# First trip's Q/K/V projection moved from the high/low split product to a plain fp32 product, with its waits and clock-keeping matmuls rearranged

A Trainium2 kernel in raw Bass, reviewed for correctness before it was run.

## The reference

~~~python
import numpy as np
import jax
import jax.numpy as jnp
def _softmax(x, axis=-1):
    return jax.nn.softmax(x, axis=axis)
def _gelu(x):
    return jax.nn.gelu(x, approximate=True)
def _silu(x):
    return jax.nn.silu(x)
def _sigmoid(x):
    return jax.nn.sigmoid(x)
def _layernorm(x, axis=-1, eps=1e-05):
    m = jnp.mean(x, axis=axis, keepdims=True)
    v = jnp.var(x, axis=axis, keepdims=True)
    return (x - m) / jnp.sqrt(v + eps)
def _scatter_add(tgt, idx, src, axis=0):
    return tgt.at[idx].add(src)
def _segment_sum(src, seg, n):
    return jax.ops.segment_sum(src, seg, n)
kernel_name = 'mk_decoder_preln_d1_seqx_r8_47845d'
def setup_inputs(seed: int=0):
    np.random.seed(seed)
    _w = jnp.asarray
    def _rec_inputs():
        import jax
        import jax.numpy as jnp
        _rk = jax.random.key(seed)
        x = -7.109e-05 + 0.9999 * jax.random.normal(jax.random.fold_in(_rk, 1), (4, 256, 256), jnp.float32)
        _lenS = 256 - jax.random.randint(jax.random.fold_in(_rk, 7), (4,), 0, max(1, 256 // 4) + 1, jnp.int32)
        _lenS2 = 256 - jax.random.randint(jax.random.fold_in(_rk, 8), (4,), 0, max(1, 256 // 4) + 1, jnp.int32)
        _ctx_512P = jax.random.normal(jax.random.fold_in(_rk, 11), (4, 16, 64), jnp.float32)
        _ctx_512c = jax.random.dirichlet(jax.random.fold_in(_rk, 511), 0.3 * jnp.ones((16,), jnp.float32), (4, 256))
        _ctx_512t = jnp.einsum('bsk,bkd->bsd', _ctx_512c, _ctx_512P)
        _ctx_512t = _ctx_512t * jax.lax.rsqrt(jnp.mean(jnp.square(_ctx_512t)) + 1e-12) * 0.953939
        ctx_512 = 2.81802e-05 + 1.00001 * (_ctx_512t + 0.3 * jax.random.normal(jax.random.fold_in(_rk, 611), (4, 256, 64), jnp.float32))
        return (x, ctx_512)
    x, ctx_512 = _rec_inputs()
    def _L0_attn_setup():
        import math
        import jax, jax.numpy as jnp
        import numpy as np
        EMBED_DIM = 256
        NUM_HEADS = 16
        HEAD_DIM = EMBED_DIM // NUM_HEADS
        CHUNK = 128
        RMS_EPS = 1e-05
        def _build_slopes(n):
            def pow2(n):
                start = 2.0 ** (-2.0 ** (-(math.log2(n) - 3)))
                return [start * start ** i for i in range(n)]
            if math.log2(n).is_integer():
                s = pow2(n)
            else:
                closest = 2 ** math.floor(math.log2(n))
                s = pow2(closest) + pow2(2 * closest)[0::2][:n - closest]
            return jnp.asarray(s, dtype=jnp.float32)
        def _rotary(x_BTHD, offset=0):
            T, D = (x_BTHD.shape[1], x_BTHD.shape[-1])
            freq = (1.0 / 1024.0) ** jnp.linspace(0.0, 1.0, D // 4, dtype=jnp.float32)
            freq = jnp.concatenate([freq, jnp.zeros(D // 4, dtype=jnp.float32)])
            t = jnp.arange(offset, offset + T, dtype=jnp.float32)
            theta = t[:, None] * freq[None, :]
            cos = jnp.cos(theta)[None, :, None, :]
            sin = jnp.sin(theta)[None, :, None, :]
            x1, x2 = jnp.split(x_BTHD.astype(jnp.float32), 2, axis=-1)
            y1 = x1 * cos + x2 * sin
            y2 = -x1 * sin + x2 * cos
            return jnp.concatenate([y1, y2], axis=-1).astype(x_BTHD.dtype)
        def _lightning_attn(q, k, v, slopes):
            B, H, T, D = q.shape
            C = CHUNK
            NC = T // C
            r = jnp.exp(-slopes)
            i = jnp.arange(C, dtype=jnp.float32)
            q_decay = r[:, None] ** (i[None, :] + 1.0)
            k_decay = r[:, None] ** (C - 1.0 - i[None, :])
            diff = i[:, None] - i[None, :]
            mask = diff >= 0
            dmask = jnp.where(mask[None], r[:, None, None] ** jnp.where(mask, diff, 0.0)[None], 0.0)
            r_C = r ** float(C)
            def reshape_chunks(x):
                return x.reshape(B, H, NC, C, D).transpose(2, 0, 1, 3, 4)
            qc, kc, vc = (reshape_chunks(q), reshape_chunks(k), reshape_chunks(v))
            def step(kv, qkv):
                qi, ki, vi = qkv
                inter = jnp.einsum('bhcd,bhde->bhce', qi * q_decay[None, :, :, None], kv)
                scores = jnp.einsum('bhcd,bhsd->bhcs', qi, ki) * dmask[None]
                intra = jnp.einsum('bhcs,bhse->bhce', scores, vi)
                kv_new = r_C[None, :, None, None] * kv + jnp.einsum('bhcd,bhce->bhde', ki * k_decay[None, :, :, None], vi)
                return (kv_new, inter + intra)
            kv0 = jnp.zeros((B, H, D, D), dtype=q.dtype)
            _, out = jax.lax.scan(step, kv0, (qc, kc, vc))
            return out.transpose(1, 2, 0, 3, 4).reshape(B, H, T, D)
        def _rms_norm(x, w):
            var = jnp.mean(jnp.square(x), axis=-1, keepdims=True)
            return x * jax.lax.rsqrt(var + RMS_EPS) * w
        key = jax.random.key(seed)
        ks = jax.random.split(key, 6)
        sc = 1.0 / math.sqrt(EMBED_DIM)
        return {'x': jax.random.normal(ks[0], (4, 512, EMBED_DIM), dtype=jnp.float32), 'Wq': jax.random.normal(ks[1], (EMBED_DIM, EMBED_DIM), dtype=jnp.float32) * sc, 'Wk': jax.random.normal(ks[2], (EMBED_DIM, EMBED_DIM), dtype=jnp.float32) * sc, 'Wv': jax.random.normal(ks[3], (EMBED_DIM, EMBED_DIM), dtype=jnp.float32) * sc, 'Wo': jax.random.normal(ks[4], (EMBED_DIM, EMBED_DIM), dtype=jnp.float32) * sc, 'rms_w': jnp.ones((EMBED_DIM,), dtype=jnp.float32)}
    _L0_attn_all = _L0_attn_setup()
    _L0_attn_in = {k: v for k, v in _L0_attn_all.items() if k in ('Wq', 'Wk', 'Wv', 'Wo', 'rms_w')}
    del _L0_attn_all
    def _L0_xattn_setup():
        import jax, jax.numpy as jnp
        import numpy as np
        EPS = 1e-06
        IMAGE_DIMS = 256
        key = jax.random.key(seed)
        k1, k2, k3 = jax.random.split(key, 3)
        B, I, J, D = (16, 256, 256, 64)
        p = jax.random.normal(k1, (B, I, J), dtype=jnp.float32)
        k_v = jax.random.normal(k2, (B, J, D), dtype=jnp.float32)
        W_k = jax.random.normal(k3, (D, D), dtype=jnp.float32) * (1.0 / np.sqrt(D))
        b_k = jnp.zeros((D,), dtype=jnp.float32)
        ln_gamma = jnp.ones((J,), dtype=jnp.float32)
        ln_beta = jnp.zeros((J,), dtype=jnp.float32)
        return {'p': p, 'k_v': k_v, 'W_k': W_k, 'b_k': b_k, 'ln_gamma': ln_gamma, 'ln_beta': ln_beta}
    _L0_xattn_all = _L0_xattn_setup()
    _L0_xattn_in = {k: v for k, v in _L0_xattn_all.items() if k in ('W_k', 'b_k', 'ln_gamma', 'ln_beta')}
    del _L0_xattn_all
    def _L0_ffn_setup():
        import jax, jax.numpy as jnp
        import numpy as np
        K_TOP = 2
        key = jax.random.key(seed)
        k0, k1, k2 = jax.random.split(key, 3)
        B, S, D, E, F = (4, 256, 256, 8, 256)
        x = jax.random.normal(k0, (B, S, D), dtype=jnp.float32)
        Wr = jax.random.normal(k1, (D, E), dtype=jnp.float32) * 0.02
        We = jax.random.normal(k2, (E, D, F), dtype=jnp.float32) * 0.02
        be = jnp.zeros((E, F), dtype=jnp.float32)
        return {'x': x, 'Wr': Wr, 'We': We, 'be': be}
    _L0_ffn_all = _L0_ffn_setup()
    _L0_ffn_in = {k: v for k, v in _L0_ffn_all.items() if k in ('Wr', 'We', 'be')}
    del _L0_ffn_all
    return {'x': x, 'ctx_512': ctx_512, 'L0_attn_Wq': _L0_attn_in['Wq'], 'L0_attn_Wk': _L0_attn_in['Wk'], 'L0_attn_Wv': _L0_attn_in['Wv'], 'L0_attn_Wo': _L0_attn_in['Wo'], 'L0_attn_rms_w': _L0_attn_in['rms_w'], 'L0_xattn_W_k': _L0_xattn_in['W_k'], 'L0_xattn_b_k': _L0_xattn_in['b_k'], 'L0_xattn_ln_gamma': _L0_xattn_in['ln_gamma'], 'L0_xattn_ln_beta': _L0_xattn_in['ln_beta'], 'L0_ffn_Wr': _L0_ffn_in['Wr'], 'L0_ffn_We': _L0_ffn_in['We'], 'L0_ffn_be': _L0_ffn_in['be']}
def reference(x, ctx_512, L0_attn_Wq, L0_attn_Wk, L0_attn_Wv, L0_attn_Wo, L0_attn_rms_w, L0_xattn_W_k, L0_xattn_b_k, L0_xattn_ln_gamma, L0_xattn_ln_beta, L0_ffn_Wr, L0_ffn_We, L0_ffn_be):
    import jax
    import jax.numpy as jnp
    def _L0_attn_ref(x, Wq, Wk, Wv, Wo, rms_w):
        import math
        import jax, jax.numpy as jnp
        import numpy as np
        EMBED_DIM = 256
        NUM_HEADS = 16
        HEAD_DIM = EMBED_DIM // NUM_HEADS
        CHUNK = 128
        RMS_EPS = 1e-05
        def _build_slopes(n):
            def pow2(n):
                start = 2.0 ** (-2.0 ** (-(math.log2(n) - 3)))
                return [start * start ** i for i in range(n)]
            if math.log2(n).is_integer():
                s = pow2(n)
            else:
                closest = 2 ** math.floor(math.log2(n))
                s = pow2(closest) + pow2(2 * closest)[0::2][:n - closest]
            return jnp.asarray(s, dtype=jnp.float32)
        def _rotary(x_BTHD, offset=0):
            T, D = (x_BTHD.shape[1], x_BTHD.shape[-1])
            freq = (1.0 / 1024.0) ** jnp.linspace(0.0, 1.0, D // 4, dtype=jnp.float32)
            freq = jnp.concatenate([freq, jnp.zeros(D // 4, dtype=jnp.float32)])
            t = jnp.arange(offset, offset + T, dtype=jnp.float32)
            theta = t[:, None] * freq[None, :]
            cos = jnp.cos(theta)[None, :, None, :]
            sin = jnp.sin(theta)[None, :, None, :]
            x1, x2 = jnp.split(x_BTHD.astype(jnp.float32), 2, axis=-1)
            y1 = x1 * cos + x2 * sin
            y2 = -x1 * sin + x2 * cos
            return jnp.concatenate([y1, y2], axis=-1).astype(x_BTHD.dtype)
        def _lightning_attn(q, k, v, slopes):
            B, H, T, D = q.shape
            C = CHUNK
            NC = T // C
            r = jnp.exp(-slopes)
            i = jnp.arange(C, dtype=jnp.float32)
            q_decay = r[:, None] ** (i[None, :] + 1.0)
            k_decay = r[:, None] ** (C - 1.0 - i[None, :])
            diff = i[:, None] - i[None, :]
            mask = diff >= 0
            dmask = jnp.where(mask[None], r[:, None, None] ** jnp.where(mask, diff, 0.0)[None], 0.0)
            r_C = r ** float(C)
            def reshape_chunks(x):
                return x.reshape(B, H, NC, C, D).transpose(2, 0, 1, 3, 4)
            qc, kc, vc = (reshape_chunks(q), reshape_chunks(k), reshape_chunks(v))
            def step(kv, qkv):
                qi, ki, vi = qkv
                inter = jnp.einsum('bhcd,bhde->bhce', qi * q_decay[None, :, :, None], kv)
                scores = jnp.einsum('bhcd,bhsd->bhcs', qi, ki) * dmask[None]
                intra = jnp.einsum('bhcs,bhse->bhce', scores, vi)
                kv_new = r_C[None, :, None, None] * kv + jnp.einsum('bhcd,bhce->bhde', ki * k_decay[None, :, :, None], vi)
                return (kv_new, inter + intra)
            kv0 = jnp.zeros((B, H, D, D), dtype=q.dtype)
            _, out = jax.lax.scan(step, kv0, (qc, kc, vc))
            return out.transpose(1, 2, 0, 3, 4).reshape(B, H, T, D)
        def _rms_norm(x, w):
            var = jnp.mean(jnp.square(x), axis=-1, keepdims=True)
            return x * jax.lax.rsqrt(var + RMS_EPS) * w
        B, T, E = x.shape
        H, D = (NUM_HEADS, HEAD_DIM)
        q = (x @ Wq).reshape(B, T, H, D)
        k = (x @ Wk).reshape(B, T, H, D)
        v = (x @ Wv).reshape(B, T, H, D)
        q = _rotary(q)
        k = _rotary(k)
        q, k, v = (t.transpose(0, 2, 1, 3) for t in (q, k, v))
        slopes = _build_slopes(H)
        attn = _lightning_attn(q, k, v, slopes)
        attn = attn.transpose(0, 2, 1, 3).reshape(B, T, E)
        attn = _rms_norm(attn, rms_w)
        return attn @ Wo
    def _L0_xattn_ref(p, k_v, W_k, b_k, ln_gamma, ln_beta):
        import jax, jax.numpy as jnp
        import numpy as np
        EPS = 1e-06
        IMAGE_DIMS = 256
        kv = k_v @ W_k.T + b_k
        out = jnp.einsum('bij,bjd->bid', p, kv)
        scale = IMAGE_DIMS ** (-0.5)
        sim = jnp.einsum('bid,bjd->bij', out, kv) * scale
        mu = jnp.mean(sim, axis=-1, keepdims=True)
        var = jnp.var(sim, axis=-1, keepdims=True)
        sim = (sim - mu) * jax.lax.rsqrt(var + EPS) * ln_gamma + ln_beta
        attn = jax.nn.softmax(sim, axis=-1)
        return attn
    def _L0_ffn_ref(x, Wr, We, be):
        import jax, jax.numpy as jnp
        import numpy as np
        K_TOP = 2
        logits = jnp.einsum('bsd,de->bse', x, Wr)
        w, sel = jax.lax.top_k(logits, K_TOP)
        w = jax.nn.softmax(w, axis=-1)
        E = We.shape[0]
        gate = jnp.einsum('bsk,bske->bse', w, jax.nn.one_hot(sel, E, dtype=w.dtype))
        out = jnp.zeros(x.shape[:2] + (We.shape[2],), dtype=x.dtype)
        for e in range(E):
            out = out + gate[..., e:e + 1] * (jnp.einsum('bsd,df->bsf', x, We[e]) + be[e])
        return out
    x = x + _L0_attn_ref(_layernorm(x, axis=-1), L0_attn_Wq, L0_attn_Wk, L0_attn_Wv, L0_attn_Wo, L0_attn_rms_w)
    x = x + _L0_xattn_ref(_layernorm(x, axis=-1), ctx_512, L0_xattn_W_k, L0_xattn_b_k, L0_xattn_ln_gamma, L0_xattn_ln_beta)
    x = x + _L0_ffn_ref(_layernorm(x, axis=-1), L0_ffn_Wr, L0_ffn_We, L0_ffn_be)
    return x
_drawn_inputs = setup_inputs
def setup_inputs(seed=0):
    import zlib
    import numpy as np
    out = dict(_drawn_inputs(seed))
    spreads = {'L0_attn_rms_w': (1.0, 0.2),
     'L0_xattn_b_k': (0.0, 0.8),
     'L0_xattn_ln_gamma': (1.0, 0.6),
     'L0_xattn_ln_beta': (0.0, 0.8),
     'L0_ffn_be': (0.0, 0.1)}
    factors = {'ctx_512': 5.503, 'L0_xattn_W_k': 8.0}
    for name, (base, spread) in spreads.items():
        noise = np.random.default_rng([zlib.crc32(name.encode()), seed]).standard_normal(out[name].shape)
        drawn = base * np.exp(spread * noise) if base else spread * noise
        out[name] = jnp.asarray(drawn.astype(out[name].dtype))
    for name, factor in factors.items():
        out[name] = (out[name] * factor).astype(out[name].dtype)
    return out
~~~

## The kernel before

This version passed the check below.

Parts that the change does not touch are left out, as marked.

~~~python
from contextlib import ExitStack
import numpy as np
import concourse.bass as bass
from concourse import mybir
F32 = mybir.dt.float32
F32R = mybir.dt.float32r
U32 = mybir.dt.uint32
ALU = mybir.AluOpType
ACT = mybir.ActivationFunctionType
AX_X = mybir.AxisListType.X
P = 128
B, T, D = 4, 256, 256
TILES = T // P
KC = D // P
H, DH = 16, 16
GROUPS = H * DH // P
PAIRS = 4
QUADS = H // 4
ROT = DH // 4
DC = 64
E, TOP = 8, 2
UNITS = TILES * E // 2
EARLY = 6
LN_EPS, RMS_EPS, SIM_EPS = 1e-5, 1e-5, 1e-6
SIM_SCALE = T ** -0.5
FRONT_STEPS, BACK_STEPS = 2, 16
C_IDENT = 0
C_COS = C_IDENT + P
C_SIN = C_COS + TILES * ROT
C_KDEC = C_SIN + TILES * 2 * ROT
C_QDEC = C_KDEC + H
C_PICK = C_QDEC + GROUPS * P
C_BLOCK = C_PICK + 4
C_IOTA = C_BLOCK + P
C_ALL = C_IOTA + E
def shape_constants():
# ... lines 37 to 57 left out
    decay = np.where(diff[:, None, :] >= 0, r[None, :, None] ** np.maximum(diff, 0)[:, None, :], 0.0)
    return c, decay.astype(f).reshape(P, H * P)
class Count:
    def __init__(self, each):
# ... lines 62 to 64 left out
    def tick(self):
        self.n += 1
        return 1
    def now(self):
        return self.i * self.each + self.n
def decoder_layer(nc, x, ctx, wq, wk, wv, wo, rms_w, w_k, b_k, ln_gamma, ln_beta, wr, we, be,
                  consts, decay, out):
    with ExitStack() as stack:
        def sb(name, shape, dt=F32):
            return stack.enter_context(nc.sbuf_tensor(name, shape, dt))
        def sem(name):
            return stack.enter_context(nc.semaphore(name))
        cst = sb("cst", [P, C_ALL])
        dec = sb("dec", [P, H, P])
        w_qkv = sb("w_qkv", [P, KC, 3 * D])
        w_qkv_s = [sb(f"w_qkv_{n}", [P, KC, 3 * D], F32R) for n in ("hi", "lo")]
        w_o = sb("w_o", [P, KC, D])
        rms_col = sb("rms_col", [P, KC])
        w_ctx = sb("w_ctx", [DC, DC])
        w_ctxT = sb("w_ctxT", [DC, TILES * DC])
        b_ctx = sb("b_ctx", [TILES * DC, 1])
        gam = sb("gam", [P, T])
        bet = sb("bet", [P, T])
        w_r = sb("w_r", [P, KC, E])
        w_r_s = sb("w_r_hi_lo", [P, KC, 2, E], F32R)
        w_e = sb("w_e", [P, KC, E * D])
        w_e_s = [sb(f"w_e_{n}", [P, KC, E * D], F32R) for n in ("hi", "lo")]
        b_e = sb("b_e", [P, D])
        b_e_s = sb("b_e_parts", [P, D], F32R)
        nhalf = sb("nhalf", [P, 2])
        act_warm = sb("act_warm", [P, 2])
        onescol = sb("onescol", [P, 1])
        ident = cst[:, C_IDENT:C_IDENT + P]
        xin = sb("xin", [P, TILES, D])
        xres = sb("xres", [P, TILES, D])
        cin = sb("cin", [P, TILES, DC])
        ctxT = sb("ctxT", [DC, T])
        kvT = sb("kvT", [TILES * DC, T])
        kv = sb("kv", [P, TILES, DC])
        stats = [sb(f"stats{n}", [P, TILES, 6]) for n in range(4)]
        mv = [sb(f"mv{n}", [P, TILES, 2]) for n in range(4)]
        ve = [sb(f"ve{n}", [P, TILES]) for n in range(4)]
        rs = [sb(f"rs{n}", [P, TILES]) for n in range(4)]
        norm = [sb(f"norm{n}", [P, TILES, D]) for n in range(3)]
        h1T = [sb(f"h1T_{n}", [P, KC, T], F32R) for n in ("hi", "lo")]
        qk = sb("qk", [P, TILES, 2 * D])
        rot_a = sb("rot_a", [P, TILES, 2 * H, 2, ROT])
        rot_b = sb("rot_b", [P, TILES, 2 * H, 2, ROT])
        vpad = sb("vpad", [P, TILES, H, 2 * DH])
        qx = sb("qx", [P, TILES, GROUPS, 4, P])
        kT = sb("kT", [P, TILES, GROUPS, P])
        kd = sb("kd", [P, D])
        qd = sb("qd", [P, GROUPS, P])
        state = sb("state", [P, GROUPS, P])
        probs = sb("probs", [P, TILES, H, P])
        attT = sb("attT", [P, TILES, GROUPS, P])
        sqT = sb("sqT", [P, TILES, GROUPS, P])
        rms_ve = sb("rms_ve", [P, TILES])
        rms_rs = sb("rms_rs", [P, TILES])
        x1 = sb("x1", [P, TILES, D])
        pT = sb("pT", [P, KC, T])
        pkvT = sb("pkvT", [TILES * DC, P])
        sim_b = sb("sim_b", [P, TILES])
        z = sb("z", [P, TILES, T])
        zg = sb("zg", [P, TILES, T])
        zb = sb("zb", [P, TILES, T])
        zmax = sb("zmax", [P, TILES])
        nmax = sb("nmax", [P, TILES])
        ez = sb("ez", [P, TILES, T])
        esum = sb("esum", [P, TILES])
        rsum = sb("rsum", [P, TILES])
        x2 = sb("x2", [P, TILES, D])
        h3T = [sb(f"h3T_{n}", [P, KC, T], F32R) for n in ("hi", "lo")]
        lg = sb("lg", [P, TILES, E])
        top = sb("top", [P, TILES, 8])
# ... lines 140 to 153 left out
        bank = [stack.enter_context(nc.psum_tensor(f"bank{n}", [P, 512], F32)) for n in range(6)]
        ebank = [stack.enter_context(nc.psum_tensor(f"ebank{n}", [P, 512], F32)) for n in range(2)]
        def is_last(b):
            return isinstance(b, int) and b == B - 1
        def biases_after(b):
            return 8 if isinstance(b, int) and b >= B - 2 else 12
        def expert_bank(b, u):
            if isinstance(b, int) and b == B - 2 and u >= EARLY:
                return bank[5 if u == 6 else 0]
            return bank[u] if 2 <= u < (EARLY if is_last(b) else 4) else ebank[(u + 1) % 2]
        s_x, s_ctx = sem("x_loaded"), sem("ctx_loaded")
        s_cst, s_dec, s_wo, s_wx, s_bx, s_gb, s_wr, s_be = (
            sem(f"{n}_loaded") for n in ("consts", "decay", "wo", "wctx", "bctx", "gamma_beta", "wr", "be"))
        s_wqkv = [sem(f"{n}_loaded") for n in ("wq", "wk", "wv")]
        s_we = [sem(f"we{k}_loaded") for k in range(KC)]
        s_const = sem("pool_consts_ready")
        s_hi, s_lo = sem("weights_high_parts"), sem("weights_low_parts")
        s_be_hi, s_be_lo = sem("biases_high_parts"), sem("biases_low_part")
        s_wqkv_hi, s_wqkv_lo = sem("wqkv_high_parts"), sem("wqkv_low_parts")
        v_front, v_back = sem("vector_front_step"), sem("vector_back_step")
        s_wo_scaled = sem("wo_scaled")
# ... lines 175 to 178 left out
        s_nT_ps = [sem(f"ln{n}_transposed") for n in (1, 2, 3)]
        s_nT = [sem(f"ln{n}_T_on_sbuf") for n in (1, 2, 3)]
        s_nT_lo = [sem(f"ln{n}_T_low_part") for n in (1, 2, 3)]
        s_xres = sem("residual_copied")
        s_qkv_ps, s_qk, s_v = sem("qkv_in_psum"), sem("qk_on_sbuf"), sem("v_on_sbuf")
        s_rb, s_rot, s_kd = sem("rotary_cross_terms"), sem("rotated"), sem("k_decayed")
        s_qkT_ps, s_qkT, s_qd = sem("qkT_in_psum"), sem("qkT_on_sbuf"), sem("q_decayed")
# ... lines 186 to 210 left out
        def _(sp):
# ... lines 212 to 214 left out
            for n, w in enumerate((wq, wk, wv)):
                sp.dma_start(w_qkv[:, :, n * D:(n + 1) * D], w.rearrange("(c p) n -> p c n", p=P)).then_inc(s_wqkv[n], 16)
            for t in range(TILES):
                sp.dma_start(b_ctx[t * DC:(t + 1) * DC], b_k.rearrange("(p a) -> p a", a=1)).then_inc(s_bx, 16)
            sp.dma_start(dec[:], decay.rearrange("p (h n) -> p h n", h=H)).then_inc(s_dec, 16)
            sp.dma_start(w_o[:], wo.rearrange("(c p) n -> p c n", p=P)).then_inc(s_wo, 16)
            for c in range(KC):
                sp.dma_start(rms_col[:, c:c + 1], rms_w[c * P:(c + 1) * P].rearrange("(p a) -> p a", a=1)).then_inc(s_wo, 16)
            for c in range(KC):
# ... lines 224 to 247 left out
        def _(pool):
# ... lines 249 to 253 left out
            pool.wait_ge(s_const, 5)
            def rsqrt(dst, src, i, ready, done, each=1):
                pool.wait_ge(ready, each * (i + 1))
                nc.gpsimd.tensor_tensor(dst[:], src[:], nhalf[:], ALU.pow).then_inc(done, 1)
            def body(i, front, back, experts):
                if back:
# ... lines 260 to 266 left out
                if back:
                    rsqrt(rs[3], ve[3], i - 1, s_sv, s_sr)
                for t in range(TILES if front else 0):
                    pool.wait_ge(s_qk, TILES * i + t + 1)
                    v = qk[:, t, :].rearrange("p (h a r) -> p h a r", a=2, r=DH // 2)
# ... lines 272 to 288 left out
        def _(act):
# ... lines 290 to 296 left out
            def body(i, front, back, experts):
                j = i - 1
                ln3_banks = ebank if front else bank[2:4]
                pkv_bank, sim_banks = (bank[2], bank[3:5]) if front else (bank[0], (bank[4], bank[1]))
                def high_weights(n):
                    act.wait_ge(s_wqkv[n], 16)
                    act.copy(w_qkv_s[0][:, :, n * D:(n + 1) * D], w_qkv[:, :, n * D:(n + 1) * D]).then_inc(s_wqkv_hi, 1)
                def high_experts(c):
                    act.wait_ge(s_we[c], 16)
                    act.copy(w_e_s[0][:, c], w_e[:, c]).then_inc(s_hi, 1)
                def transposed(n, b, banks, dst):
                    for t in range(TILES):
                        act.wait_ge(s_nT_ps[n], TILES * b + t + 1)
                        act.copy(dst[:, :, t * P:(t + 1) * P],
                                 banks[t][:, 0:D].rearrange("p (c n) -> p c n", c=KC)).then_inc(s_nT[n], 1)
                def queries_keys(t):
                    act.wait_ge(s_qkv_ps, TILES * i + t + 1)
                    act.copy(qk[:, t, :], bank[t][:]).then_inc(s_qk, 1)
                def values(t):
# ... lines 316 to 320 left out
                def normalize_similarities(t):
                    act.activation(z[:, t], sim_banks[t][:, 0:T], ACT.Identity, bias=sim_b[:, t:t + 1],
                                   scale=rs[3][:, t:t + 1]).then_inc(s_z, 1)
                def softmax_exp(t):
                    act.wait_ge(s_nm, TILES * j + t + 1)
                    act.activation(ez[:, t], zb[:, t], ACT.Exp, bias=nmax[:, t:t + 1],
                                   accum_out=esum[:, t:t + 1]).then_inc(s_ez, 1)
                def head_queries(t):
                    act.wait_ge(s_qkT_ps, TILES * i + t + 1)
                    act.copy(kT[:, t], bank[t][:, D:].rearrange("p (g n) -> p g n", g=GROUPS))
                    for k in range(4):
                        o = act.activation(qx[:, t, :, k, :], bank[t][:, 0:D].rearrange("p (g n) -> p g n", g=GROUPS),
                                           ACT.Copy, scale=cst[:, C_PICK + k:C_PICK + k + 1])
                    o.then_inc(s_qkT, 1)
                def attention_out(t):
                    act.wait_ge(s_at_ps, TILES * i + t + 1)
                    src = bank[t][:, 0:D].rearrange("p (g n) -> p g n", g=GROUPS)
                    act.activation(sqT[:, t], src, ACT.Square)
                    act.copy(attT[:, t], src).then_inc(s_at, 1)
                if back:
                    transposed(1, j, bank[4:6], pT)
                if front and not back:
                    high_weights(0)
                if front:
                    transposed(0, i, bank[0:2], h1T[0])
                if front and not back:
                    high_weights(1)
                    high_weights(2)
                    act.wait_ge(s_wctxT_ps, 1)
                    for t in range(TILES):
                        act.copy(w_ctxT[:, t * DC:(t + 1) * DC], bank[4][0:DC, 0:DC]).then_inc(s_wctxT, 1)
                if back:
                    act.wait_ge(s_pk_ps, i)
                    act.activation(pkvT[:], pkv_bank[:, 0:P], ACT.Copy, scale=SIM_SCALE).then_inc(s_pk, 1)
                if front:
                    act.wait_ge(s_c_ps, 3 * i + 1)
                    act.copy(ctxT[:], bank[5][0:DC, 0:T]).then_inc(s_c, 1)
                    act.wait_ge(s_x, 16 * (i + 1))
                    if back:
                        act.wait_ge(s_x1, TILES * i)
                    act.copy(xres[:], xin[:]).then_inc(s_xres, 1)
                if back:
                    act.wait_ge(s_sb, i)
                    normalize_similarities(0)
                    normalize_similarities(1)
                if front:
                    queries_keys(0)
                    values(0)
                    act.wait_ge(s_c_ps, 3 * i + 2)
# ... lines 370 to 379 left out
                if front:
# ... lines 381 to 383 left out
                    head_queries(1)
                if front and not back:
                    act.wait_ge(s_be, 48)
                    act.copy(b_e_s[:], b_e[:]).then_inc(s_be_hi, 1)
# ... lines 388 to 397 left out
                if front:
                    attention_out(1)
                if front and not back:
                    high_experts(1)
                if back:
# ... lines 403 to 410 left out
        def _(dve):
            vf, vb = Count(FRONT_STEPS), Count(BACK_STEPS)
            def ln_stats(n, src, ready):
# ... lines 414 to 418 left out
                dve.drain()
                nc.vector.tensor_scalar(ve[n][:], mv[n][:, :, 1], SIM_EPS if n == 3 else LN_EPS, None,
                                        ALU.add).then_inc(ready, 1)
            def ln_apply(n, src, b):
                dve.wait_ge(s_rstd[n], b + 1)
                for t in range(TILES):
                    nc.vector.tensor_scalar(norm[n][:, t, :], src[:, t, :], mv[n][:, t, 0:1], rs[n][:, t:t + 1],
                                            ALU.subtract, ALU.mult).then_inc(s_norm[n], 1)
            def low_parts(n, b, banks, dst):
                for t in range(TILES):
                    dve.wait_ge(s_nT[n], TILES * b + t + 1)
                    cols = slice(t * P, (t + 1) * P)
                    nc.vector.tensor_tensor(dst[1][:, :, cols], banks[t][:, 0:D].rearrange("p (c n) -> p c n", c=KC),
                                            dst[0][:, :, cols].bitcast(F32), ALU.subtract).then_inc(s_nT_lo[n], 1)
            def add_units(b, q):
                for n in range(4 * q, 4 * q + 4):
# ... lines 435 to 441 left out
                    last = e == E - 1
                    if last and not (isinstance(b, int) and b == 0):
                        dve.wait_ge(s_st0 if t == 0 else s_st1, 16 * b)
                    if e:
                        dve.wait_ge(s_exd, TILES * E * b + n - 1)
                    nc.vector.scalar_tensor_tensor(
                        out=outb[:, t, :] if last else acc[:, t, :],
                        in0=expert_bank(b, u)[:, (e % 2) * D:(e % 2 + 1) * D],
                        scalar=gate[:, t, e:e + 1], in1=acc[:, t, :] if e else x2[:, t, :],
                        op0=ALU.mult, op1=ALU.add).then_inc(s_exd, 1)
            def body(i, front, back, experts):
                j = i - 1
                ln3_banks = ebank if front else bank[2:4]
                pkv_bank, sim_banks = (bank[2], bank[3:5]) if front else (bank[0], (bank[4], bank[1]))
                vf.begin(i)
                vb.begin(j)
                def low_weights(n):
                    dve.wait_ge(s_wqkv_hi, n + 1)
                    nc.vector.tensor_tensor(w_qkv_s[1][:, :, n * D:(n + 1) * D], w_qkv[:, :, n * D:(n + 1) * D],
                                            w_qkv_s[0][:, :, n * D:(n + 1) * D].bitcast(F32),
                                            ALU.subtract).then_inc(s_wqkv_lo, 1)
                def low_experts(q):
                    if not (front and back) or experts:
                        return
                    cols = slice(2 * q * D, 2 * (q + 1) * D)
                    dve.wait_ge(s_hi, 1 + KC)
                    for c in range(KC):
                        nc.vector.tensor_tensor(w_e_s[1][:, c, cols], w_e[:, c, cols], w_e_s[0][:, c, cols].bitcast(F32),
                                                ALU.subtract).then_inc(s_lo, 1)
                def rotate(t):
# ... lines 472 to 539 left out
                def late(steady=None, last=None):
                    q = steady if front else last
                    if experts and q is not None:
                        add_units(i - 2, q)
                if not front and not back:
                    for q in range(E // 2):
                        add_units(i - 2, q)
                    return
                if back:
                    dve.wait_ge(s_x1, TILES * i)
                    ln_stats(1, lambda t: x1[:, t, :], s_var[1])
                if front:
                    dve.wait_ge(s_x, 16 * (i + 1))
                    ln_stats(0, lambda t: xin[:, t, :], s_var[0])
                if back:
                    ln_apply(1, x1, j)
                late(steady=0, last=0)
                if front:
                    ln_apply(0, xin, i)
                low_experts(0)
                late(steady=1)
                late(steady=2)
                if front and not back:
                    low_weights(0)
                if front:
                    low_parts(0, i, bank[0:2], h1T)
                if front and not back:
                    low_weights(1)
                    low_weights(2)
                    dve.wait_ge(s_cst, 16)
                late(last=1)
                if back:
                    dve.wait_ge(s_sim, i)
                    ln_stats(3, lambda t: sim_banks[t][:, 0:T], s_sv)
                    low_experts(1)
                    dve.wait_ge(s_sr, i)
                    nc.vector.scalar_tensor_tensor(out=sim_b[:], in0=mv[3][:, :, 0], scalar=-1.0, in1=rs[3][:],
                                                   op0=ALU.mult, op1=ALU.mult).then_inc(s_sb, 1)
                late(last=2)
                if back:
                    softmax_input(0)
                if front:
                    rotate(0)
                if back:
                    softmax_input(1)
                    residual2(0)
                if front:
                    rotate(1)
                if back:
# ... lines 589 to 596 left out
                if front:
                    if not back:
                        dve.wait_ge(s_wo, 16 * (1 + KC))
                        for c in range(KC):
                            nc.vector.tensor_scalar(w_o[:, c, :], w_o[:, c, :], rms_col[:, c:c + 1], None,
                                                    ALU.mult).then_inc(s_wo_scaled, 1)
# ... lines 603 to 619 left out
                if back:
                    route()
                if front and not back:
                    dve.wait_ge(s_be_hi, 1)
                    nc.vector.tensor_tensor(b_e_s[64:96], b_e[64:96], b_e_s[64:96].bitcast(F32), ALU.subtract).then_inc(s_be_lo, 1)
# ... lines 625 to 627 left out
                if front:
# ... lines 629 to 635 left out
                    for t in range(TILES):
                        dve.wait_ge(s_y, TILES * i + t + 1)
                        nc.vector.scalar_tensor_tensor(out=x1[:, t, :], in0=bank[2 + t][:, 0:D],
                                                       scalar=rms_rs[:, t:t + 1], in1=xres[:, t, :],
                                                       op0=ALU.mult, op1=ALU.add).then_inc(s_x1, 1)
                assert (not front or vf.n == vf.each) and (not back or vb.n == vb.each), (vf.n, vb.n)
            passes(dve, body)
        @block.tensor
        def _(pe):
            pe.wait_ge(s_cst, 16)
            def split_product(dst, a, b, a_cols, b_cols):
                parts = [(0, 0), (1, 0), (0, 1)]
                for n, (ka, kb) in enumerate(parts):
                    for c in range(KC):
                        mm = pe.matmul(dst, a[ka][:, c, a_cols], b[kb][:, c, b_cols],
                                       start=(n == 0 and c == 0), stop=(n == 2 and c == KC - 1))
                return mm
            def keep_clock(n, dst, cols=512):
                for _ in range(n):
                    pe.matmul(dst[:, 0:cols], ident, cst[:, 0:cols], start=True, stop=True)
            def transposes(n, b, banks):
                for t in range(TILES):
                    pe.wait_ge(s_norm[n], TILES * b + t + 1)
                    for c in range(KC):
                        mm = pe.transpose(banks[t][:, c * P:(c + 1) * P], norm[n][:, t, c * P:(c + 1) * P], ident)
                    mm.then_inc(s_nT_ps[n], 1)
            def body(i, front, back, experts):
                j = i - 1
                ln3_banks = ebank if front else bank[2:4]
                pkv_bank, sim_banks = (bank[2], bank[3:5]) if front else (bank[0], (bank[4], bank[1]))
                first = isinstance(i, int) and i == 0
                def expert_unit(b, u):
                    q, t = divmod(u, TILES)
                    if is_last(b):
                        if u < 2:
                            pe.wait_ge(s_exd, TILES * E * (b - 1) + 8 + 3 + t)
                        elif u == 2:
                            pe.wait_ge(s_lg_read, b + 1)
                        elif u >= EARLY:
                            pe.wait_ge(s_exd, TILES * E * b + 3 + t)
                    elif u == 1:
                        pe.wait_ge(s_lg_read, b + 1)
                    elif u in (2, 3):
                        pe.wait_ge(s_x1, TILES * (b + 1) + t + 1)
                    elif isinstance(b, int) and b == B - 2 and u >= EARLY:
                        pass
                    elif u >= 4:
                        pe.wait_ge(s_exd, TILES * E * b + (0 if u < 6 else 8) + 3 + t)
                    split_product(expert_bank(b, u)[:], h3T, w_e_s, slice(t * P, (t + 1) * P),
                                  slice(2 * q * D, 2 * (q + 1) * D)).then_inc(s_ex, 1)
                def qkv(t):
                    pe.wait_ge(s_nT_lo[0], TILES * i + t + 1)
                    cols = slice(t * P, (t + 1) * P)
                    split_product(bank[t][:], h1T, w_qkv_s, cols, slice(0, 2 * D))
                    if first and t == 0:
                        pe.wait_ge(s_wqkv_lo, 3)
                    if t == 0:
                        pe.wait_ge(s_c, 3 * i + 1)
                    elif back:
                        pe.wait_ge(s_z, TILES * i)
                    split_product(bank[2 + t][:, 0:D], h1T, w_qkv_s, cols, slice(2 * D, 3 * D)).then_inc(s_qkv_ps, 1)
                def scores(t):
                    pe.wait_ge(s_v, TILES * (i + 1))
                    pe.wait_ge(s_qkT, TILES * i + t + 1)
                    for g in range(GROUPS):
                        for half in range(2):
                            n = 2 * g + half
                            if t > 0:
                                pe.wait_ge(s_sc, QUADS * (TILES * i + t - 1) + n + 1)
                            rows = slice(64 * half, 64 * half + 64)
                            pe.matmul(bank[2 + n][:], kT[rows, t, g, :], qx[rows, t, g, :, :],
                                      start=True, stop=True).then_inc(s_sc_ps, 1)
                def state_product():
                    pe.wait_ge(s_kd, i + 1)
                    for g in range(GROUPS):
                        vg = vpad[:, 0].rearrange("p (k a) n -> p k (a n)", a=2)[:, g * PAIRS:(g + 1) * PAIRS]
                        vg = vg.rearrange("p k (u n) -> p k u n", n=DH)[:, :, 0:4:3, :]
                        mm = pe.matmul(bank[0][:, g * P:(g + 1) * P], kd[:, g * P:(g + 1) * P], vg,
                                       start=True, stop=True)
                    mm.then_inc(s_st_ps, 1)
                def attend(t):
                    if t == 0:
                        pe.wait_ge(s_st, i + 1)
                    else:
                        pe.wait_ge(s_qd, i + 1)
                    for g in range(GROUPS):
                        for par in range(2):
                            for q in range(PAIRS):
                                h = g * 8 + q * 2 + par
                                if h % 4 == 0:
                                    pe.wait_ge(s_sc, QUADS * (TILES * i + t) + h // 4 + 1)
                                mm = pe.matmul(bank[t][32 * q:32 * q + 32, g * P:(g + 1) * P], vpad[:, t, h, :],
                                               probs[:, t, h, :],
                                               start=(par == 0), stop=(par == 1 and t == 0))
                        if t == 1:
                            for q in range(PAIRS):
                                mm = pe.matmul(bank[t][32 * q:32 * q + 32, g * P:(g + 1) * P],
                                               state[:, g, 32 * q:32 * q + 32], qd[:, g, :], start=False, stop=True)
                    mm.then_inc(s_at_ps, 1)
                def project(t):
                    pe.wait_ge(s_at, TILES * i + t + 1)
                    for g in range(GROUPS):
                        mm = pe.matmul(bank[4 + t][:, 0:1], sqT[:, t, g, :], onescol[:],
                                       start=(g == 0), stop=(g == GROUPS - 1))
                    mm.then_inc(s_ss, 1)
                    for g in range(GROUPS):
                        mm = pe.matmul(bank[2 + t][:, 0:D], attT[:, t, g, :], w_o[:, g, :],
                                       start=(g == 0), stop=(g == GROUPS - 1))
                    mm.then_inc(s_y, 1)
                def late(steady=(), last=()):
                    for u in (steady if front else last) if experts else ():
                        if back or u >= EARLY:
                            expert_unit(i - 2, u)
                if front and back and not experts:
                    keep_clock(3, ebank[0])
                if experts:
                    pe.wait_ge(s_lo, 1 + KC * E // 2)
                late(steady=(0, 1, 2, 3, 4), last=(0, 1))
                if back:
                    transposes(1, j, bank[4:6])
                late(steady=(5,), last=(2,))
                if front:
                    if experts:
                        pe.wait_ge(s_gb_sb, i - 1)
                    pe.wait_ge(s_ctx, 16 * (i + 1))
                    transposes(0, i, bank[0:2])
                if back:
                    if experts and front:
                        pe.wait_ge(s_exd, TILES * E * (i - 2) + 7)
                    pe.wait_ge(s_c, 3 * i)
                    pe.wait_ge(s_nT[1], TILES * i)
                    for c in range(TILES):
                        for t in range(TILES):
                            mm = pe.matmul(pkv_bank[t * DC:(t + 1) * DC, 0:P], kv[:, c, :], pT[:, c, t * P:(t + 1) * P],
                                           start=(c == 0), stop=(c == TILES - 1))
                    mm.then_inc(s_pk_ps, 1)
                late(last=(3,))
                if front:
                    for t in range(TILES):
                        mm = pe.transpose(bank[5][0:DC, t * P:(t + 1) * P], cin[:, t, :], ident)
                    mm.then_inc(s_c_ps, 1)
                if first:
                    pe.wait_ge(s_wx, 16)
                    pe.transpose(bank[4][0:DC, 0:DC], w_ctx[:], ident[0:DC, 0:DC]).then_inc(s_wctxT_ps, 1)
                if back:
                    if experts and front:
                        pe.wait_ge(s_exd, TILES * E * (i - 2) + 8)
                    pe.wait_ge(s_pk, i)
                    for t in range(TILES):
                        half = slice(t * DC, (t + 1) * DC)
                        mm = pe.matmul(sim_banks[t][:, 0:T], pkvT[half, :], kvT[half, :], start=True, stop=True)
                    mm.then_inc(s_sim, 1)
                if first:
                    keep_clock(1, ebank[0])
                late(steady=(6,), last=(4, 5, 6, 7))
                if back and not front:
                    pe.wait_ge(s_exd, TILES * E * (i - 2) + 8)
                    keep_clock(6, bank[2])
                if front:
                    if first:
                        pe.wait_ge(s_wqkv_lo, 2)
                    qkv(0)
                    if first:
                        pe.wait_ge(s_wctxT, TILES)
                    pe.matmul(bank[5][:, 0:T], w_ctxT[:], ctxT[:], start=True, stop=True).then_inc(s_c_ps, 1)
                    qkv(1)
                    for t in range(TILES):
                        if t == 0:
                            pe.wait_ge(s_c, 3 * i + 2)
                        pe.wait_ge(s_rot, TILES * i + t + 1)
                        for b in range(2 * GROUPS):
                            mm = pe.transpose(bank[t][:, b * P:(b + 1) * P], qk[:, t, b * P:(b + 1) * P], ident)
                        mm.then_inc(s_qkT_ps, 1)
                        if t == 0:
                            for c in range(TILES):
                                mm = pe.transpose(bank[5][:, c * DC:(c + 1) * DC], kvT[0:DC, c * P:(c + 1) * P], ident[0:DC, 0:DC])
                            mm.then_inc(s_c_ps, 1)
                            late(steady=(7,))
                            if not experts:
                                keep_clock(2, ebank[0])
                    pe.wait_ge(s_c, 3 * i + 3)
                    scores(0)
                if back:
                    if front and experts:
                        pe.wait_ge(s_exd, TILES * E * j)
                    transposes(2, j, ln3_banks)
                    if not front:
                        pe.wait_ge(s_z, TILES * i)
                        keep_clock(1, bank[1])
                if first:
                    keep_clock(1, ebank[0])
                if front:
                    state_product()
                    scores(1)
                if back:
                    pe.wait_ge(s_lo, 1)
                    for t in range(TILES):
                        pe.wait_ge(s_nT_lo[2], TILES * j + t + 1)
                        for n in range(2):
                            for c in range(KC):
                                w = w_r_s[:, c] if n == 0 else w_r_s[:, c, 0]
                                dst = ln3_banks[0][:, t * 2 * E:(t * 2 + 2 - n) * E]
                                mm = pe.matmul(dst, h3T[n][:, c, t * P:(t + 1) * P], w,
                                               start=(n == 0 and c == 0), stop=(n == 1 and c == KC - 1))
                    mm.then_inc(s_lg, 1)
                if front:
                    attend(0)
                    if first:
                        keep_clock(1, ebank[0], 256)
                    attend(1)
                    pe.wait_ge(s_wo_scaled, KC)
                    project(0)
                elif back:
                    for u in range(3):
                        expert_unit(j, u)
                if back:
# ... lines 852 to 855 left out
                    for t in range(TILES):
                        mm = pe.transpose(bank[0][:, t * P:(t + 1) * P], gate_s[:, t, :].bitcast(F32), ident)
                    mm.then_inc(s_gT_ps, 1)
                if front:
                    project(1)
                elif back:
                    expert_unit(j, 3)
                if back:
                    pe.wait_ge(s_gT, i)
                    for t in range(TILES):
                        mm = pe.matmul(bank[1][:, t * D:(t + 1) * D], gateT[:, t * P:(t + 1) * P], b_e_s[:],
                                       start=True, stop=True)
                    mm.then_inc(s_gb_ps, 1)
                if back and not front:
                    for u in range(4, EARLY):
                        expert_unit(j, u)
            passes(pe, body)
_INS = ["x", "ctx_512", "L0_attn_Wq", "L0_attn_Wk", "L0_attn_Wv", "L0_attn_Wo", "L0_attn_rms_w",
        "L0_xattn_W_k", "L0_xattn_b_k", "L0_xattn_ln_gamma", "L0_xattn_ln_beta",
        "L0_ffn_Wr", "L0_ffn_We", "L0_ffn_be"]
def kernel(**inputs):
# ... lines 877 to 882 left out
    for name, value in named:
        a = np.ascontiguousarray(value)
        arrays[f"in_{name}"] = a
        args.append(nc.dram_tensor(f"in_{name}", a.shape, mybir.dt.from_np(a.dtype), kind="ExternalInput").ap())
    args.append(nc.dram_tensor("out_0", (B, T, D), F32, kind="ExternalOutput").ap())
    decoder_layer(nc, *args)
    r = _run(nc, [arrays], core_ids=[0])
    return r.results[0]["out_0"]
~~~

## The change

On the first trip the Q/K/V projection had to wait until the weights and the transposed LayerNorm output were split into high and low float32r parts. The new version multiplies the unsplit fp32 weights by an unsplit fp32 copy of the transposed activations, `h1T_full`, so TensorE can start as soon as the weight loads and the ScalarE copies land. Later trips keep the three-term split product, with the low-part count shifted by one trip and the wait for all low weights at the head of `qkv(0)`. The clock-keeping matmul before `qkv(0)` on the first trip moves to its start, and one of 256 columns is added there.

~~~diff
--- before.py
+++ after.py
@@ -106,8 +106,9 @@
         ve = [sb(f"ve{n}", [P, TILES]) for n in range(4)]
         rs = [sb(f"rs{n}", [P, TILES]) for n in range(4)]
         norm = [sb(f"norm{n}", [P, TILES, D]) for n in range(3)]
         h1T = [sb(f"h1T_{n}", [P, KC, T], F32R) for n in ("hi", "lo")]
+        h1T_full = sb("h1T_full", [P, KC, T])
         qk = sb("qk", [P, TILES, 2 * D])
         rot_a = sb("rot_a", [P, TILES, 2 * H, 2, ROT])
         rot_b = sb("rot_b", [P, TILES, 2 * H, 2, ROT])
         vpad = sb("vpad", [P, TILES, H, 2 * DH])
@@ -341,9 +342,9 @@
                     transposed(1, j, bank[4:6], pT)
                 if front and not back:
                     high_weights(0)
                 if front:
-                    transposed(0, i, bank[0:2], h1T[0])
+                    transposed(0, i, bank[0:2], h1T[0] if back else h1T_full)
                 if front and not back:
                     high_weights(1)
                     high_weights(2)
                     act.wait_ge(s_wctxT_ps, 1)
@@ -560,9 +561,9 @@
                 late(steady=1)
                 late(steady=2)
                 if front and not back:
                     low_weights(0)
-                if front:
+                if front and back:
                     low_parts(0, i, bank[0:2], h1T)
                 if front and not back:
                     low_weights(1)
                     low_weights(2)
@@ -682,14 +683,30 @@
                     elif u >= 4:
                         pe.wait_ge(s_exd, TILES * E * b + (0 if u < 6 else 8) + 3 + t)
                     split_product(expert_bank(b, u)[:], h3T, w_e_s, slice(t * P, (t + 1) * P),
                                   slice(2 * q * D, 2 * (q + 1) * D)).then_inc(s_ex, 1)
+                def full_product(dst, cols, w_cols):
+                    for c in range(KC):
+                        mm = pe.matmul(dst, h1T_full[:, c, cols], w_qkv[:, c, w_cols], start=(c == 0), stop=(c == KC - 1))
+                    return mm
+                def qkv_first(t):
+                    pe.wait_ge(s_nT[0], TILES * (i + 1) if t == 0 else TILES * i + t + 1)
+                    cols = slice(t * P, (t + 1) * P)
+                    if t == 0:
+                        pe.wait_ge(s_wqkv[0], 16)
+                        pe.wait_ge(s_wqkv[1], 16)
+                    full_product(bank[t][:], cols, slice(0, 2 * D))
+                    if t == 0:
+                        pe.wait_ge(s_wqkv[2], 16)
+                    full_product(bank[2 + t][:, 0:D], cols, slice(2 * D, 3 * D)).then_inc(s_qkv_ps, 1)
                 def qkv(t):
-                    pe.wait_ge(s_nT_lo[0], TILES * i + t + 1)
+                    if first:
+                        return qkv_first(t)
+                    if t == 0:
+                        pe.wait_ge(s_wqkv_lo, 3)
+                    pe.wait_ge(s_nT_lo[0], TILES * (i - 1) + t + 1)
                     cols = slice(t * P, (t + 1) * P)
                     split_product(bank[t][:], h1T, w_qkv_s, cols, slice(0, 2 * D))
-                    if first and t == 0:
-                        pe.wait_ge(s_wqkv_lo, 3)
                     if t == 0:
                         pe.wait_ge(s_c, 3 * i + 1)
                     elif back:
                         pe.wait_ge(s_z, TILES * i)
@@ -745,8 +762,11 @@
                 def late(steady=(), last=()):
                     for u in (steady if front else last) if experts else ():
                         if back or u >= EARLY:
                             expert_unit(i - 2, u)
+                if first:
+                    keep_clock(1, ebank[0])
+                    keep_clock(1, ebank[0], 256)
                 if front and back and not experts:
                     keep_clock(3, ebank[0])
                 if experts:
                     pe.wait_ge(s_lo, 1 + KC * E // 2)
@@ -784,17 +804,13 @@
                     for t in range(TILES):
                         half = slice(t * DC, (t + 1) * DC)
                         mm = pe.matmul(sim_banks[t][:, 0:T], pkvT[half, :], kvT[half, :], start=True, stop=True)
                     mm.then_inc(s_sim, 1)
-                if first:
-                    keep_clock(1, ebank[0])
                 late(steady=(6,), last=(4, 5, 6, 7))
                 if back and not front:
                     pe.wait_ge(s_exd, TILES * E * (i - 2) + 8)
                     keep_clock(6, bank[2])
                 if front:
-                    if first:
-                        pe.wait_ge(s_wqkv_lo, 2)
                     qkv(0)
                     if first:
                         pe.wait_ge(s_wctxT, TILES)
                     pe.matmul(bank[5][:, 0:T], w_ctxT[:], ctxT[:], start=True, stop=True).then_inc(s_c_ps, 1)
~~~

## The check

The check is the build for the chip, then a run in the instruction-level simulator with its race detector on. The run must end, and the outputs must be finite and agree with the reference within bounds. The ways it can end:

A. it passes
B. a data race: two accesses to the same memory (SBUF, PSUM or DRAM) that nothing orders, a PSUM bank conflict among them
C. a semaphore race: a wait that different increments can meet, or an increment or clear that is not ordered with a wait and can change what the wait sees
D. deadlock or hang: instructions wait on each other for ever, whether the build finds the cycle, the simulator stops, or the run times out
E. NaN or inf turns up in an output or on the way
F. wrong values: finite, but they differ from the reference by more than the check allows
G. a read of memory that was never written or still holds another tile's data, or an access out of bounds
H. the build refuses the kernel: no space, an operand or instruction that the hardware rules do not allow, or a check of the builder such as low-precision accumulation
I. the chip stops the program with an error

## The review, before the run

**`h1T_full`.** ACT writes it in `transposed(0, i, bank[0:2], h1T[0] if back else h1T_full)`. PE reads it after `pe.wait_ge(s_nT[0], TILES * (i + 1) if t == 0 else TILES * i + t + 1)`. At i=0 both values are 2, so both tile copies are done. The same wait frees banks 0 and 1 from ACT's reads, and DVE no longer reads those banks in `low_parts` on this trip. Safe.

**Raw weights.** Each third of `w_qkv` has its own DMA semaphore, and PE waits for 16 on `s_wqkv[0]`, `[1]` and `[2]` before the slices it uses. ACT and DVE only read `w_qkv`. Safe.

**Low-part counts.** `low_parts(0, ...)` now runs only when `front and back`, so trip 1 yields counts 1 and 2. PE waits for `TILES * (i - 1) + t + 1`, which is 1 and 2 at i=1 and 3 and 4 at i=2. The counts match.

**Split weights.** `s_wqkv_lo >= 3` at `qkv(0)` of later trips covers all three low parts. It also covers the high parts, because DVE waited for `s_wqkv_hi` before each subtraction. Safe.

**Banks 2 and 3, trip 0.** Nothing uses them before `qkv_first`. `s_qkv_ps` still rises once per tile, after both products. Safe.

**Moved `keep_clock`.** It reads `cst[:, 0:512]` after `s_cst`, and `C_ALL` is 564. It writes only `ebank[0]`. Safe.

**Space and operands.** `h1T_full` adds 2 KiB per partition. The tensors shown total about 165 KiB, against roughly 208 KiB usable. Both operands are F32, and each output is at most 512 columns in one bank. Numerics improve, if anything.

**`ctxT` and bank 5, trip 0: the least trusted place.** The old `qkv(0)` contained `if t == 0: pe.wait_ge(s_c, 3 * i + 1)`. It stood before the V product, but it also guarded the next matmul in the PE stream:

`pe.matmul(bank[5][:, 0:T], w_ctxT[:], ctxT[:], start=True, stop=True)`

That matmul reads `ctxT` and overwrites bank 5. ACT produces `ctxT` with `act.copy(ctxT[:], bank[5][0:DC, 0:T]).then_inc(s_c, 1)`. With `first` true, `qkv` returns through `qkv_first`, which has no `s_c` wait.

What PE waits for from `qkv_first(0)` up to that matmul:
- `s_nT[0] >= 2`: the ACT copies into `h1T_full`, earlier in ACT's stream than the `ctxT` copy.
- `s_wqkv[0..2] >= 16`: DMA loads only.
- `s_wctxT >= TILES`: the two `w_ctxT` copies. In ACT's stream these come just before `act.wait_ge(s_c_ps, 3 * i + 1)` and the `ctxT` copy.

So the last ACT event known to PE is the second `w_ctxT` copy, and the `ctxT` copy is the next ACT compute instruction. PE's next `s_c` wait, `3 * i + 2`, comes after the matmul. The old `s_wqkv_lo` waits, also removed, came through DVE from `s_wqkv_hi`. They covered only ACT work before the `ctxT` copy, so they would not have helped.

Two pairs are therefore unordered: ACT's write of `ctxT` against PE's read, and ACT's read of bank 5 against PE's write. The Trainium skill's PSUM page says such access to one bank and quadrant must be semaphore-guarded. Here partitions 0–63 and columns 0–255 overlap outright.

The fp32 products may be slow enough that ACT usually finishes first, leaving correct values. That is timing, not order, and a race detector reports the pair. If PE does arrive first, it reads an unwritten `ctxT`.

Later trips still take the `s_c >= 3i+1` wait, so the hole is in trip 0 alone.

**Deadlock.** PE waits on ACT and DMA events that do not depend on later PE work, so no cycle appears.

Chances: A 4%, B 88%, C 1%, D 1%, E 2%, F 1%, G 2%, H 1%, I 0%.

Forecast: B

## The result

The version failed with a data race.

~~~text
RaceCondition: Single-core race (core 0)
READ(ctxT) without proper synchronization with prior op WRITE(ctxT) which is Activation instruction #12, but this READ is only synchronized with Activation instructions through #11.
Prior Instruction I-251 : ACT TensorCopy wait:S[context_step_in_psum]>=1 out=[dt.float32@ctxT_set:[[256, 64], [1, 256]]] in=[dt.float32@bank5_set:[[512, 64], [1, 256]]]  update:S[context_step_on_sbuf]++1
Current Instruction I-1226 :  PE Matmult wait:S[wctxT_ready]>=2 out=[dt.float32@bank5_set:[[512, 128], [1, 256]]] in=[dt.float32@ctxT_set:[[256, 64], [1, 256]], dt.float32@w_ctxT_set:[[128, 64], [1, 128]]] start_tensor_calc=True stop_tensor_calc=True tile_size=(64, 128) tile_position=(0, 0)  update:S[context_step_in_psum]++1
~~~

## The repair

A later version passed the same check. Against the failing version:

~~~diff
--- before.py
+++ after.py
@@ -683,19 +683,19 @@
                     elif u >= 4:
                         pe.wait_ge(s_exd, TILES * E * b + (0 if u < 6 else 8) + 3 + t)
                     split_product(expert_bank(b, u)[:], h3T, w_e_s, slice(t * P, (t + 1) * P),
                                   slice(2 * q * D, 2 * (q + 1) * D)).then_inc(s_ex, 1)
                 def full_product(dst, cols, w_cols):
                     for c in range(KC):
                         mm = pe.matmul(dst, h1T_full[:, c, cols], w_qkv[:, c, w_cols], start=(c == 0), stop=(c == KC - 1))
                     return mm
                 def qkv_first(t):
-                    pe.wait_ge(s_nT[0], TILES * (i + 1) if t == 0 else TILES * i + t + 1)
+                    pe.wait_ge(s_nT[0], t + 1)
                     cols = slice(t * P, (t + 1) * P)
                     if t == 0:
                         pe.wait_ge(s_wqkv[0], 16)
                         pe.wait_ge(s_wqkv[1], 16)
                     full_product(bank[t][:], cols, slice(0, 2 * D))
                     if t == 0:
                         pe.wait_ge(s_wqkv[2], 16)
                     full_product(bank[2 + t][:, 0:D], cols, slice(2 * D, 3 * D)).then_inc(s_qkv_ps, 1)
                 def qkv(t):
@@ -806,18 +806,19 @@
                         mm = pe.matmul(sim_banks[t][:, 0:T], pkvT[half, :], kvT[half, :], start=True, stop=True)
                     mm.then_inc(s_sim, 1)
                 late(steady=(6,), last=(4, 5, 6, 7))
                 if back and not front:
                     pe.wait_ge(s_exd, TILES * E * (i - 2) + 8)
                     keep_clock(6, bank[2])
                 if front:
                     qkv(0)
                     if first:
+                        pe.wait_ge(s_c, 1)
                         pe.wait_ge(s_wctxT, TILES)
                     pe.matmul(bank[5][:, 0:T], w_ctxT[:], ctxT[:], start=True, stop=True).then_inc(s_c_ps, 1)
                     qkv(1)
                     for t in range(TILES):
                         if t == 0:
                             pe.wait_ge(s_c, 3 * i + 2)
                         pe.wait_ge(s_rot, TILES * i + t + 1)
                         for b in range(2 * GROUPS):
                             mm = pe.transpose(bank[t][:, b * P:(b + 1) * P], qk[:, t, b * P:(b + 1) * P], ident)
~~~

## Which parts matter

Each of these was run through the same check:

- only the part of the repair at lines 692 to 692 (from `pe.wait_ge(s_nT[0], TILES * (i + 1) if t == 0 else TILES * i + t + 1)`) of the failing version: failed with a data race, as before
- only the part of the repair at lines 815 to 815 (from `pe.wait_ge(s_wctxT, TILES)`) of the failing version: passed the check

## Why

**Before the change.** On trip 0 the V product inside `qkv(0)` was preceded by `if t == 0:` / `pe.wait_ge(s_c, 3 * i + 1)`, that is `s_c >= 1`. This wait came before everything later in the PE stream, including the matmul right after `qkv(0)`:

`pe.matmul(bank[5][:, 0:T], w_ctxT[:], ctxT[:], start=True, stop=True).then_inc(s_c_ps, 1)`

That matmul reads `ctxT` and overwrites columns 0 to 255 of bank 5. ACT makes `ctxT` with `act.copy(ctxT[:], bank[5][0:DC, 0:T]).then_inc(s_c, 1)`. So the single wait in `qkv(0)` ordered both the write of `ctxT` and the last read of the old contents of bank 5.

**The fault.** With `if first:` / `return qkv_first(t)`, trip 0 skips the rest of `qkv`. `qkv_first` waits for `s_nT[0]` and the three `s_wqkv` semaphores, but not for `s_c`. After it, PE waits only for `pe.wait_ge(s_wctxT, TILES)`, which is 2, before the bank 5 matmul.

**How the message comes about.** On trip 0, ACT's order after `high_weights(2)` is:

1. The two `w_ctxT` copies, which raise `s_wctxT` to 2.
2. `act.wait_ge(s_c_ps, 3 * i + 1)`.
3. The `ctxT` copy.

The listing shows that wait carried on the copy itself: I-251, `wait:S[context_step_in_psum]>=1`. The latest ACT instruction that PE has waited for is therefore the second `w_ctxT` copy, and the `ctxT` copy is the one directly after it. That fits "WRITE(ctxT) which is Activation instruction #12" and "only synchronized with Activation instructions through #11". The reported Matmult has `wait:S[wctxT_ready]>=2`, writes bank 5 and reads `ctxT` and `w_ctxT`, so it is this matmul.

PE's next wait on `s_c`, `3 * i + 2`, comes after the matmul and cannot order it.

**The repair.** `pe.wait_ge(s_c, 1)` under `if first:`, before `pe.wait_ge(s_wctxT, TILES)`, restores the lost edge. `s_c` becomes 1 when the `ctxT` copy completes. The wait therefore covers the write of `ctxT` and also ACT's read of bank 5. It adds no cycle: the copy needs `s_c_ps >= 1`, which comes from PE's `cin` transposes earlier in PE's own stream. This orders the two engines; it does not hide the pair from the checker. The run with this part alone passed.

The other part of the repair changes `TILES * (i + 1) if t == 0 else TILES * i + t + 1` to `t + 1`. On trip 0 this lets tile 0 start after one ACT copy instead of two. It has nothing to do with the fault: with it alone, the run failed with a data race as before.

**Not settled.** The tool named only the `ctxT` pair. The bank 5 pair (ACT reads, PE writes) lacked the same order, but no run shows it reported. No run shows whether the values would have been wrong.

## On a chip

Yes, it could do harm: the engines run independently, so if TensorE reached the matmul first it would use a stale or half-written `ctxT`. If its write met ScalarE's read of bank 5, the Trainium skill's PSUM page says this raises `PSUM_COLLISION` and that colliding reads mostly return wrong data. This rests on the code and that page; whether the timing on a chip would ever bring the two together is not shown.

## The review in hindsight

The review was right in both letter and place. The deciding step was to ask what else the removed `if t == 0: pe.wait_ge(s_c, 3 * i + 1)` had guarded, beyond the V product it stood before. It then listed the waits PE still had from `qkv_first(0)` up to the bank 5 matmul.

Placing `s_wctxT >= TILES` in ACT's stream showed that the last known ACT event was the second `w_ctxT` copy and that the `ctxT` copy came next. That is the tool's #11 against #12. The review also checked that the removed `s_wqkv_lo` waits could not have supplied the order through DVE.

It named two unordered pairs; the tool printed one, and the same missing wait explains both. The run shows no real flaw in it.

## What to carry to other kernels

When a special path for the first trip returns early from a shared helper, list every wait it skips and find every later instruction on that engine that relied on it. A wait can guard a buffer and a PSUM bank used well after the helper returns. For each such instruction, find the latest instruction of the producing engine that the remaining waits cover, directly or through a third engine; if the producer is even one instruction later, those waits do not order the pair.
